# A change to a kernel

A Trainium2 kernel in raw Bass. Each change is traced through the code before it is run; then its result is given, and at the end why.

## The inputs

From the reference program:

~~~python
kernel_name = 'mk_perceiver_d4_seqx_r8_a6d029'
~~~

The reference program's inputs, by name, type and shape:

~~~text
x: float32 [32, 32, 128]
ctx_1024: float32 [32, 257, 128]
fside_Bx16xSxS2_0: float32 [32, 16, 32, 257]
mask_BxS2_bk1: bool [32, 257]
L0_xattn_Wk: float32 [128, 128]
L0_xattn_Wv: float32 [128, 128]
L0_xattn_bv: float32 [128]
L0_xattn_Wq: float32 [128, 128]
L0_xattn_bq: float32 [128]
L0_xattn_Wo: float32 [128, 128]
L0_xattn_bo: float32 [128]
L0_attn_Wq: float32 [128, 128]
L0_attn_Wk: float32 [128, 128]
L0_attn_Wv: float32 [128, 128]
L0_attn_Wg: float32 [128, 128]
L0_attn_Wo: float32 [128, 128]
L0_attn_gamma: float32 [128]
L0_attn_beta: float32 [128]
L0_ffn_Wg: float32 [128, 8]
L0_ffn_Ws1: float32 [128, 256]
L0_ffn_Ws3: float32 [128, 256]
L0_ffn_Ws2: float32 [256, 128]
L0_ffn_We1: float32 [8, 128, 256]
L0_ffn_We3: float32 [8, 128, 256]
L0_ffn_We2: float32 [8, 256, 128]
L1_xattn_Wq: float32 [128, 1024]
L1_xattn_Wkv: float32 [128, 2048]
L1_xattn_Wo: float32 [1024, 128]
L1_xattn_bo: float32 [128]
L1_attn_wq: float32 [128, 128]
L1_attn_wk: float32 [32, 128]
L1_attn_wv: float32 [32, 128]
L1_attn_wo: float32 [128, 128]
L1_ffn_gate_w: float32 [128, 4]
L1_ffn_gate_b: float32 [4]
L1_ffn_dp_w1: float32 [128, 64]
L1_ffn_dp_b1: float32 [64]
L1_ffn_dp_w2: float32 [64, 1]
L1_ffn_dp_b2: float32 [1]
L1_ffn_ew1: float32 [4, 128, 256]
L1_ffn_eb1: float32 [4, 256]
L1_ffn_ew2: float32 [4, 256, 128]
L1_ffn_eb2: float32 [4, 128]
L2_xattn_Wq: float32 [128, 128]
L2_xattn_Wk: float32 [128, 128]
L2_xattn_Wv: float32 [128, 128]
L2_xattn_Wo: float32 [128, 128]
L2_xattn_W1: float32 [512, 128]
L2_xattn_b1: float32 [512]
L2_xattn_W2: float32 [128, 512]
L2_xattn_b2: float32 [128]
L2_xattn_g1: float32 [128]
L2_xattn_be1: float32 [128]
L2_xattn_g2: float32 [128]
L2_xattn_be2: float32 [128]
L2_attn_Wq: float32 [128, 128]
L2_attn_bq: float32 [128]
L2_attn_Wk: float32 [128, 128]
L2_attn_bk: float32 [128]
L2_attn_Wv: float32 [128, 128]
L2_attn_bv: float32 [128]
L2_attn_Wo: float32 [128, 128]
L2_attn_bo: float32 [128]
L2_attn_rel_bias: float32 [32, 16]
L2_attn_W1: float32 [128, 128]
L2_attn_b1: float32 [128]
L2_attn_W2: float32 [128, 128]
L2_attn_b2: float32 [128]
L2_ffn_Wg: float32 [4, 128, 4]
L2_ffn_bg: float32 [4, 4]
L2_ffn_W1: float32 [4, 128, 512]
L2_ffn_b1: float32 [4, 512]
L2_ffn_W2: float32 [4, 512, 128]
L2_ffn_b2: float32 [4, 128]
L3_xattn_Wq: float32 [128, 128]
L3_xattn_bq: float32 [128]
L3_xattn_Wk: float32 [128, 128]
L3_xattn_bk: float32 [128]
L3_xattn_Wv: float32 [128, 128]
L3_xattn_bv: float32 [128]
L3_xattn_Wo: float32 [128, 128]
L3_xattn_bo: float32 [128]
L3_attn_W_qkv: float32 [384, 128]
L3_attn_W_proj: float32 [128, 128]
L3_attn_b_proj: float32 [128]
L3_attn_ln_gamma: float32 [128]
L3_attn_ln_beta: float32 [128]
L3_attn_spatial_centers: float32 [128, 2]
L3_ffn_U1: float32 [128, 32]
L3_ffn_V1: float32 [32, 512]
L3_ffn_b1: float32 [512]
L3_ffn_U2: float32 [512, 32]
L3_ffn_V2: float32 [32, 128]
L3_ffn_b2: float32 [128]
~~~

## The kernel

This version passes the check below. Parts that the changes do not touch are left out, as marked.

~~~python
from contextlib import ExitStack
import concourse.bass as bass
from concourse import mybir
F32 = mybir.dt.float32
I32 = mybir.dt.int32
ALU = mybir.AluOpType
ACT = mybir.ActivationFunctionType
AX = mybir.AxisListType.X
P = 128
B = 32
S = 32
NT = B * S // P
TOK = B * S
KEYS = 257
KPAD = 260
H = 16
HG = 4
DK = 8
FQ = P + 1
DH1 = 64
UNIT = 256
# ... lines 22 to 27 stand in the diff
    groups = {
# ... lines 29 to 66 left out
    def up(self, name, k=1):
        self.n[name] = self.n.get(name, 0) + k
        return self.value(name)
# ... lines 70 to 83 left out
def perceiver(nc, ctxT, ctxN, fside, mask, wpack, wrows, l1x_w, units, relb, x_in, out):
    ctx = ExitStack()
    with ctx:
        def sb(name, shape, dt=F32):
# ... lines 88 to 95 left out
        ZT = sb("ZT", [P, TOK])
        OT = sb("OT", [P, TOK])
        ACC = sb("ACC", [P, NT, P])
        ACCB = sb("ACCB", [P, NT, P])
        CTX = sb("CTX", [P, 2, 2592])
        WB = sb("WB", [P, 2, WCOLS])
# ... lines 102 to 104 left out
        SM = sb("SM", [P, 1456])
# ... lines 106 to 111 stand in the diff
        def w(name):
            a, n = SPANS[name]
            return W[:, a:a + n]
        def row(name):
            return RB[:, ROWS.index(name), :]
        def rows_t(name, nt=NT):
            return row(name).unsqueeze(1).broadcast_to([P, nt, P])
        def flat_rows(name):
            return row(name).unsqueeze(1).broadcast_to([P, NT, P])
        def col(name, n=1):
            a = SPANS["cols"][0] + COLS[name]
            return W[:, a:a + n]
        def ar(a, n):
            return AR[:, a:a + n]
# ... lines 126 to 128 left out
        names = """act_ran dve_ran pool_ran
# ... lines 130 to 147 left out
            ck_ready ck_taken ck_taken_d ck_taken_p cq_ready cq_taken  cv_ready cv_taken c_vb_ready
# ... lines 149 to 155 stand in the diff
        l0_at = lambda s: CTX[:, s % 6, 0:l0_size] if s % 6 < 2 else ar(7172 + l0_size * (s % 6 - 2), l0_size)
# ... lines 157 to 159 left out
        l0_qp = ar(0, TOK)
        l0_qt = ar(TOK, TOK)
        l0_p = [ar(2048 + KEYS * k, KEYS) for k in range(4)]
# ... lines 163 to 199 left out
        x_u = ar(10004, 96).rearrange("p (h n) -> p h n", h=3)
# ... lines 201 to 206 stand in the diff
        c_last = SM[0:32, 924:1052]
# ... lines 208 to 212 left out
        c_q = ar(0, TOK)
# ... lines 214 to 223 left out
        c_rt = ACCB[:, 0:4, :].rearrange("p t n -> p (t n)")
# ... lines 225 to 227 left out
        r_by_bucket = ACCB[:, 0, :].rearrange("p (m k) -> p m k", m=4)
# ... lines 229 to 242 stand in the diff
        tile_of = lambda a: lambda t: a[:, t, :]
# ... lines 244 to 246 left out
        f_pt = ar(3072, TOK)
# ... lines 248 to 264 left out
        def _(sp):
            seen = Tally(sp)
            sp.dma_start(X[:, :, :], x_in).then_inc(sig["x_landed"], 16)
            a, cols = SPANS["group_first"]
            sp.dma_start(W[:, a:a + cols], wpack[:, a:a + cols]).then_inc(sig["w_first"], 16)
            sp.dma_start(c_last, ctxN[:, 2 * P:KEYS, 0:P].rearrange("b j f -> b (j f)"))\
                .then_inc(sig["last_landed"], 16)
            def load_units(layer, trips=1):
                u0, nu = FF_UNITS[layer]
                if seen.n.get("down_ready"):
                    sp.wait_ge(sig["down_ready"], seen.up("down_ready", 0))
                def load(u, q, free):
                    if free:
                        sp.wait_ge(sig["down_ready"], seen.up("down_ready", 2))
# ... lines 279 to 303 left out
            def l0_load(s):
                if s >= 6:
                    sp.wait_ge(sig["l0s_u"], s - 5)
                if s >= L0_TURNED:
                    src = ctxT[4 * s:4 * s + 4, :, :].rearrange("j p k -> p j k")
                    sp.dma_start(l0_cT[s], src).then_inc(sig[f"keys_landed{s - L0_TURNED}"], 16)
                src = ctxN[4 * s:4 * s + 4, 0:2 * P, :].rearrange("j (p c) f -> p j (c f)", c=2)
                sp.dma_start(l0_cn[s].rearrange("p j c f -> p j (c f)"), src)                    .then_inc(sig[f"l0_rows_landed{s % 6}"], 16)
            for s in range(L0X_STEPS):
                l0_load(s)
            sp.wait_ge(sig["w_l0"], 16)
            load_units("l0f")
            def l1_load(b, k, free):
                if free:
                    sp.wait_ge(sig["yu_ready"], seen.up("yu_ready"))
                    sp.wait_ge(sig["yl_ready"], seen.up("yl_ready"))
                d = sig[f"ctx_landed{k}"]
                sp.dma_start(c_T[k], ctxT[bass.ds(b, 1), :, :].rearrange("j p k -> (j p) k")).then_inc(d, 16)
                src = ctxN[bass.ds(b, 1), 0:2 * P, :].rearrange("j (c p) f -> (j p) c f", c=2)
                sp.dma_start(c_N[k], src).then_inc(d, 16)
                src = ctxN[bass.ds(b, 1), 2 * P:KEYS, :].rearrange("j p f -> (j p) f").broadcast_to([P, FQ])
                sp.dma_start(y_last[k], src).then_inc(d, 16)
# ... lines 326 to 328 left out
            sp.wait_ge(sig["l0s_u"], L0X_STEPS)
# ... lines 330 to 333 left out
            def x_load(b, k, free, with_bias):
                if free:
                    sp.wait_ge(sig["xmax"], seen.up("xmax", 2))
                    sp.wait_ge(sig["xs_ready"], seen.up("xs_ready", 2))
                d = sig[f"ctx_landed{k}"]
                sp.dma_start(c_T[k], ctxT[bass.ds(b, 1), :, :].rearrange("j p k -> (j p) k")).then_inc(d, 16)
                if with_bias:
                    src = fside[bass.ds(b, 1), :, :].rearrange("j (g p) k -> (j p) g k", g=HG)
                    sp.dma_start(c_F[k], src).then_inc(d, 16)
# ... lines 343 to 349 left out
            sp.wait_ge(sig["yu_ready"], seen.up("yu_ready", 0))
            x_loads(True)
            load_units("l2x")
            def kv_load(b0, n, name):
                slot = kv_slot(b0)
                dst = CTX[:, :, :].rearrange("p a n -> p (a n)")[:, KPAD * slot:KPAD * (slot + n)]
                sp.dma_start(dst.rearrange("p (j k) -> p j k", j=n), ctxT[b0:b0 + n, :, :].rearrange("j p k -> p j k"))\
                    .then_inc(sig[name], 16)
            sp.wait_ge(sig["xmax"], seen.up("xmax", 0))
# ... lines 359 to 370 stand in the diff
                sp.dma_start(*to_tokens(u)).then_inc(sig["pair_out_landed"], 16)
            load_units("l2f")
            sp.wait_ge(sig["kv_ready"], 48)
            for b in range(LIVE):
                x_load(b, b % 4, b >= 4, False)
            load_units("l3f")
            sp.wait_ge(sig["w_l3"], 16)
            u0, v2 = FF_UNITS["l3f"][0], SPANS["l3f_v2"][0]
            for c in range(4):
                r = slice(32 * c, 32 * c + 32)
                src = units[u0 + c // 2:u0 + c // 2 + 1, 0:32, P * (c % 2):P * (c % 2) + P]
                sp.dma_start(V1R[r, :], src.rearrange("u p n -> (u p) n")).then_inc(sig["rank_landed"], 16)
                if c:
                    sp.dma_start(W[r, v2:v2 + P], wpack[0:32, v2:v2 + P]).then_inc(sig["rank_landed"], 16)
            for a, b, ready, k in ((0, 4, "out_d", 1), (4, 6, "out_a", 1), (6, 8, "out_d", 2)):
                sp.wait_ge(sig[ready], k)
                sp.dma_start(out[:, a:b, :], X[:, a:b, :]).then_inc(sig["out_landed"], 16)
            sp.wait_ge(sig["out_landed"], 48)
        @block.tensor
        def _(pe):
            seen = Tally(pe)
            bank = lambda k: PS[:, k, :]
# ... lines 393 to 402 left out
            def keep_clock(k, times, cols=512):
                for _ in range(times):
                    pe.matmul(PS[:, k, 0:cols], ident, W[:, 0:cols], start=True, stop=True, skip_group_check=True)
            def half_taken(hh):
                name = ("turned_a", "turned_d")[hh]
                pe.wait_ge(sig[name], seen.up(name))
# ... lines 409 to 420 left out
            def project(src, weight, halves=None):
                for t in range(NT):
                    if halves and t % 4 == 0:
                        halves(t // 4)
                    m = pe.matmul(PS[:, 6 + t // 4, 128 * (t % 4):128 * (t % 4) + 128],
                                  src[:, P * t:P * t + P], weight, start=False, stop=True, skip_group_check=True)
                    if t % 4 == 3:
                        m.then_inc(sig["proj_ready"], 1)
# ... lines 429 to 431 left out
                def up(q, hh, first=False):
                    if hh == 0:
                        pe.wait_ge(sig[f"unit_landed{q}"], seen.up(f"unit_landed{q}", 16))
                    for c in range(2):
                        if not first:
                            pe.wait_ge(sig["h_ready"], seen.up("h_ready"))
                        m = pe.matmul(bank(2 * c), WB[:, q, 128 * c:128 * c + 128],
                                      src[:, 512 * hh:512 * hh + 512], start=True, stop=True)
                        if gated:
                            m = pe.matmul(bank(2 * c + 1), WB[:, q, UNIT + 128 * c:UNIT + 128 * c + 128],
                                          src[:, 512 * hh:512 * hh + 512], start=True, stop=True)
                        m.then_inc(sig["up_ready"], 1)
# ... lines 444 to 735 left out
            def taken(*names):
                for name in names:
                    pe.wait_ge(sig[name], seen.up(name))
# ... lines 739 to 747 left out
            def c_scores(half, groups, query, causal=False):
                for tt in range(4):
                    for b in range(4):
                        for g in groups:
                            r = slice(32 * g, 32 * g + 32)
                            n = 16 * half + 4 * tt + b
                            m = pe.matmul(c_out_at(half, b, g)[:, P * tt:P * tt + P], query(n)[r],
                                          c_kb[r, P * n:P * n + P], start=not causal, stop=True,
# ... lines 756 to 762 stand in the diff
                    m = pe.transpose(PS[:, u if to is None else to, P * tt:P * tt + P], c_p[u][:, P * tt:P * tt + P],
# ... lines 764 to 773 left out
            def c_weigh(u):
# ... lines 775 to 786 left out
                if u % 4 == 2:
                    m.then_inc(sig["c_values"], 1)
# ... lines 789 to 809 left out
            def self_attention(q, k, v, o, wrote, causal, bias=None):
# ... lines 811 to 818 left out
                def keys(bank_k, part):
# ... lines 820 to 858 left out
                if bias:
                    pe.wait_ge(sig["bias_ready"], bias)
# ... lines 861 to 872 left out
            def kv_project(b, k):
                pe.matmul(PS[:, k, 0:KEYS], w("l3x_k"), kv_T[kv_slot(b)][:, 0:KEYS], start=True, stop=True)\
                    .then_inc(sig["kv_ready"], 1)
                for c in range(2):
                    m = pe.matmul(PS[:, k + 1, P * c:P * c + P], kv_T[kv_slot(b)][:, P * c:P * c + P], w("l3x_v"),
                                  start=True, stop=True)
                m.then_inc(sig["kv_ready"], 1)
# ... lines 880 to 918 stand in the diff
                c_turn(0)
# ... lines 920 to 960 left out
            def cross(kname, vname, biased, src, bias=None):
# ... lines 962 to 1038 left out
                def x_stored(b):
                    q = b % 2
                    keys = kv_k(b) if b >= LIVE else None
# ... lines 1042 to 1056 left out
                if biased:
                    x_four(first=True)
                    seen.loop(B // 4 - 2, {f"ctx_landed{k}": 32 for k in range(4)} |
                              {"xmax": 8, "xexp": 16, "xsum_spread": 8, "xt_ready": 12} |
                              {k: 4 for k in "xk_taken xv_taken xqb xpt_a xpt_d".split()}, lambda i: x_four())
                    x_four(last=True)
                    x_turn(1, 0, last=True)
                    x_turn(1, 1, last=True)
# ... lines 1065 to 1072 stand in the diff
                    x_turn(1, 1, last=True)
                    x_pv(2, values=kv_v(B - 2))
                    x_pv(3, values=kv_v(B - 1))
                seen.up("xt_ready", 3)
                seen.up("xmax", 2 if biased else 2 * B)
                if bias:
                    pe.wait_ge(sig["bias_ready"], bias)
# ... lines 1080 to 1094 left out
            wide(2, w("l2a_q"), XNT, True).then_inc(sig["lin_ready"], 1)
            wide(4, w("l2a_k"), XNT).then_inc(sig["lin_ready"], 1)
            wide(6, w("l2a_v"), XNT).then_inc(sig["lin_ready"], 1)
            pair_attention()
            pe.wait_ge(sig["c_pt_taken"], 16)
            pe.wait_ge(sig["sum_ready"], 1)
# ... lines 1101 to 1122 stand in the diff
                turn(XN) if r == 0 else turn(ACC, "down_used")
                src = XNT if r == 0 else ZT
                def gates():
                    for t in range(NT):
                        m = pe.matmul(PS[:, 6, 4 * t:4 * t + 4], src[:, P * t:P * t + P],
# ... lines 1128 to 1133 stand in the diff
            pe.wait_ge(sig["w_l3"], 16)
# ... lines 1135 to 1137 left out
            project(OT, w("l3x_o"))
            keep_clock(2, 1)
            self_attention("l3a_q", "l3a_k", 1, "l3a_o", 5, False, 10)
            turn(XN)
            for hh in range(2):
                half_taken(hh)
                pe.matmul(bank(2 + hh), VW[:, 3, :], XNT[:, 512 * hh:512 * hh + 512], start=True, stop=True)\
                    .then_inc(sig["lin_ready"], 1)
# ... lines 1146 to 1156 left out
            pe.wait_ge(sig["rank_landed"], 16 * 7)
# ... lines 1158 to 1197 left out
        def _(act):
            seen = Tally(act)
            def f(o, i, fn=ACT.Identity, **k):
                return act.activation(o, i, fn, **k)
# ... lines 1202 to 1232 left out
            def ff(layer, gates=None, between=None):
                gated, fn, _ = LAYERS_FF[layer]
                nu = FF_UNITS[layer][1]
                def half(q, hh, landed=False):
# ... lines 1237 to 1244 left out
                    for c in range(2):
# ... lines 1246 to 1248 left out
                        f(f_h[hh][:, c, :], PS[:, 2 * c, :], fn,
                                 bias=WB[:, q, 3 * UNIT + c:3 * UNIT + c + 1]).then_inc(sig["h_ready"], 1)
# ... lines 1251 to 1437 left out
            def c_weighed(half):
                act.wait_ge(sig["c_values"], seen.up("c_values"))
                act.copy(c_un[half], PS[:, 4 * half, :]).then_inc(sig["c_un_taken"], 1)
                act.wait_ge(sig["c_un_taken"], seen.up("c_un_taken"))
            def self_attention(scale, second_norm=False):
                norm(carried_tile, XN)
                turned(XNT[:, :])
                if second_norm:
                    act.wait_ge(sig["second_var"], 1)
                    f(second, second, ACT.Sqrt, bias=eps_col).then_inc(sig["second_std"], 1)
# ... lines 1448 to 1451 left out
                for half in range(2):
# ... lines 1453 to 1457 left out
                    f(c_q[:, 512 * half:512 * half + 512], PS[:, 4, :], scale=scale).then_inc(sig["cq_taken"], 1)
# ... lines 1459 to 1462 left out
                for hh, name in enumerate(("x_half_a", "x_half_d")):
                    act.copy(flat(X)[:, 512 * hh:512 * hh + 512], PS[:, 6 + hh, :]).then_inc(sig[name], 1)
# ... lines 1465 to 1493 left out
            def entropy():
                act.wait_ge(sig["gate_entropy"], seen.up("gate_entropy"))
                f(g_z[:, 2, :], g_z[:, 1, :], ACT.Exp, scale=-1.0).then_inc(sig["gate_act"], 1)
                act.wait_ge(sig["gate_act"], seen.up("gate_act"))
# ... lines 1498 to 1506 stand in the diff
                    act.wait_ge(sig["xk_ready"], seen.up("xk_ready"))
                    f(x_k[k % 2], PS[:, 0, 0:KEYS], bias=col(bk) if bk else 0.0).then_inc(sig["xk_taken"], 1)
# ... lines 1509 to 1559 left out
            turned(ZT[:, :], LAYERS_FF["l2x"][1], scale=z_scale, bias=z_shift)
# ... lines 1561 to 1564 left out
            act.wait_ge(sig["lin_ready"], seen.up("lin_ready"))
# ... lines 1566 to 1590 stand in the diff
                name = "ck_taken" if h else "act_ran"
# ... lines 1592 to 1603 left out
            act.wait_ge(sig["c_out"], 4)
# ... lines 1605 to 1619 stand in the diff
                f(g_e[:, 0:32], g_e[:, 0:32], ACT.Exp).then_inc(sig["gate_act"], 1)
                act.wait_ge(sig["gate_act"], seen.up("gate_act"))
                prepare(LAYERS_FF["l2f"][1])
            for r in range(4):
                turned(XNT[:, :] if r == 0 else ZT[:, :], LAYERS_FF["l2f"][1])
# ... lines 1625 to 1631 left out
            act.wait_ge(sig["lin_ready"], seen.up("lin_ready"))
            seen.up("lin_ready")
            act.copy(f_pt[:, 0:512], PS[:, 2, :]).then_inc(sig["lin_taken"], 1)
            act.wait_ge(sig["lin_taken"], seen.up("lin_taken"))
            for hh in range(2):
                for c in range(4):
                    act.wait_ge(sig["up_ready"], seen.up("up_ready"))
                    f(r_h[hh][c], PS[:, r_up[hh][c], :], LAYERS_FF["l3f"][1],
                      bias=WB[:, c // 2, 3 * UNIT + c % 2:3 * UNIT + c % 2 + 1]).then_inc(sig["h_ready"], 1)
                    act.wait_ge(sig["h_ready"], seen.up("h_ready"))
            act.wait_ge(sig["down_ready"], seen.up("down_ready", 2))
            act.copy(ZT[:, 512:768], PS[:, 5, 0:256]).then_inc(sig["turned_a"], 1)
            act.wait_ge(sig["turned_a"], seen.up("turned_a"))
            act.wait_ge(sig["proj_ready"], 2 * 9 + 2)
            act.copy(flat(X)[:, 512:768], PS[:, 7, 0:256]).then_inc(sig["out_a"], 1)
            act.wait_ge(sig["out_a"], 1)
        @block.vector
        def _(dve):
            seen = Tally(dve)
            def tt(o, a, b, op):
                return dve.tensor_tensor(o, a, b, op)
# ... lines 1653 to 1725 left out
                dve.tensor_reduce(g_m, rk, AX, ALU.add).then_inc(sig["dve_ran"], 1)
# ... lines 1727 to 1735 left out
                dve.tensor_reduce(g_m, gl, AX, ALU.max).then_inc(sig["dve_ran"], 1)
# ... lines 1737 to 1739 left out
            def ff(layer, into=ACC, middle=None):
                gated, _, weighed = LAYERS_FF[layer]
                u0, nu = FF_UNITS[layer]
                def hidden(hh):
# ... lines 1744 to 1895 left out
                dve.tensor_scalar(lq[:, t4, :], PS[:, b4, 0:256], 0.0, None, ALU.max).then_inc(sig["dve_ran"], 1)
# ... lines 1897 to 1907 left out
            dve.tensor_reduce(r1, qk.rearrange("p (m d) -> p m d", d=DK), AX, ALU.add).then_inc(sig["dve_ran"], 1)
# ... lines 1909 to 1913 left out
            dve.tensor_reduce(r2, qs.rearrange("p (m d) -> p m d", d=DK), AX, ALU.add).then_inc(sig["dve_ran"], 1)
            dve.wait_ge(sig["dve_ran"], seen.up("dve_ran"))
            dve.tensor_scalar(r2, r2, 1e-6, None, ALU.add).then_inc(sig["dve_ran"], 1)
# ... lines 1917 to 1939 left out
            dve.tensor_copy(g_l, g_e).then_inc(sig["dve_ran"], 1)
            dve.wait_ge(sig["dve_ran"], seen.up("dve_ran"))
            rank_gates(8, w("rank_low8"))
            dve.tensor_scalar(g_rank, g_rank, 2.0, None, ALU.is_lt).then_inc(sig["dve_ran"], 1)
# ... lines 1944 to 1946 left out
                dve.tensor_scalar(f_w[:, :, 0:8], f_w[:, :, 0:8], 1.0 / 3.0, None, ALU.mult).then_inc(sig["dve_ran"], 1)
# ... lines 1948 to 1955 left out
            dve.tensor_scalar(y_hi, MK[:, :, :], 10.0, -5.0, ALU.mult, ALU.add).then_inc(sig["dve_ran"], 1)
# ... lines 1957 to 2015 left out
                dve.tensor_reduce(c_max[u], src, AX, ALU.max).then_inc(sig["dve_ran"], 1)
# ... lines 2017 to 2043 left out
            def c_values(k, halves=(0, 1)):
                for half in halves:
                    dve.wait_ge(sig["cv_ready"], seen.up("cv_ready"))
                    dve.transpose(c_vc[:, 512 * half:512 * half + 512], PS[:, k + half, :]).then_inc(sig["cv_taken"], 1)
                    dve.wait_ge(sig["cv_taken"], seen.up("cv_taken"))
            def attend(pairs=False, then=None):
                if not pairs:
# ... lines 2051 to 2058 left out
                    c_values(2)
                    seen.up("x_half_d")
                    if then:
                        then()
# ... lines 2063 to 2069 stand in the diff
                c_sums(7)
                c_close(1, pairs)
# ... lines 2072 to 2090 left out
            dve.tensor_scalar(z(1), z(0), -1.0, None, ALU.mult).then_inc(sig["dve_ran"], 1)
# ... lines 2092 to 2094 left out
            dve.tensor_scalar(z(0), z(0), 0.0, None, ALU.max).then_inc(sig["dve_ran"], 1)
# ... lines 2096 to 2099 left out
            dve.tensor_scalar(z(0), z(0), 0.5, 1.0 / 1.5, ALU.subtract, ALU.mult).then_inc(sig["dve_ran"], 1)
            dve.wait_ge(sig["dve_ran"], seen.up("dve_ran"))
            dve.tensor_scalar(z(0), z(0), 0.0, 1.0, ALU.max, ALU.min).then_inc(sig["dve_ran"], 1)
            dve.wait_ge(sig["dve_ran"], seen.up("dve_ran"))
            dve.tensor_scalar(z(0), z(0), 3.0, 1.0, ALU.mult, ALU.add).then_inc(sig["dve_ran"], 1)
            dve.wait_ge(sig["dve_ran"], seen.up("dve_ran"))
            dve.tensor_scalar(z(1), z(0), 1.5, 1.0, ALU.is_ge, ALU.add).then_inc(sig["dve_ran"], 1)
            dve.wait_ge(sig["dve_ran"], seen.up("dve_ran"))
            dve.tensor_scalar(z(4), z(0), 2.5, None, ALU.is_gt).then_inc(sig["dve_ran"], 1)
# ... lines 2109 to 2111 left out
            dve.tensor_scalar(z(4), z(0), 3.5, None, ALU.is_ge).then_inc(sig["dve_ran"], 1)
# ... lines 2113 to 2116 left out
            tt(rk, rk, z(1).unsqueeze(2).broadcast_to([P, NT, 4]), ALU.is_lt).then_inc(sig["dve_ran"], 1)
# ... lines 2118 to 2130 left out
            def cross(biased, bv):
                dve.wait_ge(sig["last_ready"], seen.up("last_ready"))
                if biased:
                    dve.tensor_copy(z_scale, PS[:, 7, P:P + 1]).then_inc(sig["dve_ran"], 1)
                    dve.tensor_copy(z_shift, PS[:, 7, 2 * P:2 * P + 1]).then_inc(sig["dve_ran"], 1)
# ... lines 2136 to 2220 left out
                if bv:
                    dve.tensor_scalar(OT[:, :], OT[:, :], col(bv), None, ALU.add).then_inc(sig["x_out"], 1)
# ... lines 2223 to 2232 left out
            tt(flat(ACC), PSF[:, 3072:4096], flat_rows("l2x_b2"), ALU.add).then_inc(sig["acc_ready"], 1)
# ... lines 2234 to 2247 left out
            stats(tile_of(X), range(4, NT))
# ... lines 2249 to 2269 stand in the diff
            seen.up("dve_ran")
            for h in (2, 3):
                name = "ck_taken_d" if h == 3 else "dve_ran"
# ... lines 2273 to 2291 stand in the diff
                if hh == 0:
# ... lines 2293 to 2302 left out
            dve.tensor_copy(flat(ACC), flat(XN)).then_inc(sig["dve_ran"], 1)
# ... lines 2304 to 2314 left out
                dve.tensor_scalar(g_rank[:, 0:32], g_rank[:, 0:32], 2.0, None, ALU.is_lt).then_inc(sig["dve_ran"], 1)
# ... lines 2316 to 2336 left out
                dve.wait_ge(sig["second_root"], 1)
# ... lines 2338 to 2344 stand in the diff
            dve.tensor_copy(ZT[:, 0:512], PS[:, 4, :]).then_inc(sig["down_used"], 1)
# ... lines 2346 to 2349 left out
            dve.tensor_copy(ZT[:, 768:1024], PS[:, 4, 0:256]).then_inc(sig["down_used"], 1)
# ... lines 2351 to 2355 left out
        def _(pool):
# ... lines 2357 to 2364 left out
            def bias(name):
# ... lines 2366 to 2375 left out
            for g in ("l0", "l1", "l2", "l3"):
                a, cols = SPANS["group_" + g]
                if g == "l1":
                    pool.dma_start(RB[:, 1:, :], wrows[:, 1:, :].rearrange("a r n -> (a) r n")
                                   .broadcast_to([P, len(ROWS) - 1, P])).then_inc(sig["rows_landed"], 16)
# ... lines 2381 to 2385 left out
            for j in range(4):
                pool.dma_start(r_raw[32 * j:32 * j + 32], relb.broadcast_to([32, 512])).then_inc(sig["relb_landed"], 16)
# ... lines 2388 to 2539 left out
            bias("l2x_be2")
# ... lines 2541 to 2543 left out
            pool.wait_ge(sig["z_scaled"], 1)
# ... lines 2545 to 2560 stand in the diff
                pool.tensor_scalar(keys[:, :, h], of, w("mask4")[:, h:h + 1], None, ALU.mult)\
                    .then_inc(sig["ck_taken_p" if h == 3 else "pool_ran"], 1)
                if h < 3:
                    seen.up("pool_ran")
            pool.wait_ge(sig["ck_taken_p"], 1)
# ... lines 2566 to 2572 stand in the diff
                    pool.wait_ge(sig["turned"], 2 * 16)
                    pool.tensor_tensor(X[:, :, :], X[:, :, :], ACC[:, :, :], ALU.add).then_inc(sig["sum_ready"], 1)
# ... lines 2575 to 2577 left out
            bias("l3x_bo")
            spread(True)
            normed(16)
            pool.tensor_tensor(x_shift, row("l3a_lnb"), row("l3a_bp"), ALU.add).then_inc(sig["pool_ran"], 1)
# ... lines 2582 to 2600 left out
def kernel(**inputs):
# ... lines 2602 to 2608 left out
    def put(name, m):
        at, n = SPANS[name]
        m = np.asarray(m)
        wp[:m.shape[0], at:at + m.shape[1]] = m
# ... lines 2613 to 2634 left out
    put("l1f_gate", a["L1_ffn_gate_w"])
    put("l1f_dp1", a["L1_ffn_dp_w1"])
    put("l1f_dp2", a["L1_ffn_dp_w2"])
    for c in "qkvo":
        put("l2x_" + c, a["L2_xattn_W" + c].T)
        put("l3x_" + c, a["L3_xattn_W" + c].T)
    by_feature = np.arange(P).reshape(16, 8).T.reshape(-1)
# ... lines 2642 to 2648 stand in the diff
    put("onehot", np.tile(one_hot_buckets().reshape(32, 1024), (4, 1)))
    put("l2f_gate", np.concatenate(list(a["L2_ffn_Wg"]), 1))
    for i, c in enumerate("qkv"):
        put("l3a_" + c, a["L3_attn_W_qkv"][128 * i:128 * i + 128].T)
    put("l3a_o", a["L3_attn_W_proj"].T)
    put("l3f_u1", a["L3_ffn_U1"])
    put("l3f_v2", a["L3_ffn_V2"])
# ... lines 2656 to 2745 left out
~~~

## The check

Each version is built for the chip and then run in the instruction-level simulator with its race detector on. The run must end, and the outputs must be finite and agree with the reference within bounds. A version can fail by a data race, a semaphore race, a deadlock, NaN or inf, wrong values, a read of memory that it has not written, or a refusal by the build. The simulator fills memory that was never written with NaN and refuses most reads of bytes that still belong to an earlier tile. The race detector takes semaphore waits and drains, with what follows from them, as order. Queue order serves between TensorE's matmuls and transposes, except in the row-tile case below; on another engine it does not order a compute instruction's write after an earlier compute instruction's read, whatever the distance. It also counts as data races, when nothing orders them, two engines on one PSUM bank and 32-partition quadrant, reads included; two matmuls from different row tiles of one tiling mode into one bank and quadrant; and two Pool instructions in which different Q7 cores both read or both write the same 16 partitions, the cores being counted from each operand's start partition. A wait on an engine's compute instruction covers its earlier compute instructions. Most reads of SBUF or PSUM bytes last written under another tensor's name are refused, padding included.

## Change 1, to the kernel above

~~~diff
--- before.py
+++ after.py
@@ -22,6 +22,7 @@
 WCOLS = 3 * UNIT + 2
 LN_EPS = 1e-5
 LIVE = 8
+KV_EARLY = 8
 KV = 513
 L0X_STEPS = B // 4
 def weight_plan():
@@ -106,6 +107,8 @@
         AR = sb("AR", [P, 24624])
         MK = sb("MK", [P, 3, B], I32)
         VW = sb("VW", [P, 4, P])
+        dram = nc.dram_tensor("pair_dram", (3, P, TOK), F32, kind="Internal").ap()
+        pair_dram = [dram[k] for k in range(3)]
         V1R = sb("V1R", [P, P])
         PS = ctx.enter_context(nc.psum_tensor("PS", [P, 8, 512], F32))
         PSF = PS[:, :, :].rearrange("p b n -> p (b n)")
@@ -149,7 +152,7 @@
             c_scores c_shift c_exp c_rec c_turned c_pt_taken c_values c_un_taken c_spread c_rec_turned c_rec_taken c_select c_out
             second_var second_std second_root
             kv_ready kv_taken kv_taken_a
-            pair_staged pair_staged_d pair_v pair_q pair_landed pair_out_landed pair_pool bias_turned bias_taken_r rank_landed""".split()
+            pair_staged pair_staged_d pair_sent pair_sent_k pair_landed pair_v pair_out_landed pair_out_pool bias_turned rank_landed""".split()
         sig = {n: ctx.enter_context(nc.semaphore(n)) for n in names}
         block = ctx.enter_context(nc.Block())
         l0_size = 4 * KPAD + 8 * FQ
@@ -201,6 +204,11 @@
         x_at = lambda g: 256 * (g % 2) + P * (g // 2)
         x_bank = lambda g: 2 + 2 * (g % 2) + g // 2
         kv_T = [CTX[:, :, :].rearrange("p a n -> p (a n)")[:, KPAD * j:KPAD * j + KPAD] for j in range(19)]
+        kv_order = [20 + n for n in range(12)] + [LIVE + n for n in range(12)]
+        kv_bank = lambda m: 2 * (m % 3) if m < 12 else 2 + 2 * (m % 2)
+        def kv_counts(m):
+            d = 2 * KV_EARLY + (2 * (m + 1) if m < 6 else 12 + min(m - 5, 6))
+            return d, 0 if m < 6 else m - 5 if m < 12 else 6 + 2 * (m - 11)
         kv_slot = lambda b: b - 20 if b >= 20 else b + 4 if b < 15 else b - 15
         kv_k = lambda b: ar(12312 + KV * (b - LIVE), KEYS)
         kv_v = lambda b: ar(12312 + KV * (b - LIVE) + KEYS, 256).rearrange("p (c n) -> p c n", c=2)
@@ -229,14 +237,15 @@
         r_small = ACCB[:, 1, 0:32]
         second = SM[:, 728:736]
         x_shift = Y[:, 0, :]
-        c_v = ar(17408, TOK)
-        c_tokens = ar(2048, 3072)
-        c_pairs = ar(14336, 3072)
-        staged = lambda k: c_tokens.rearrange("p (u k x) -> p k u x", u=H, k=3)[:, k]
-        pair_part = lambda k: c_pairs.rearrange("p (c k m) -> p k m c", c=H, k=3)[:, k]
-        def to_pairs(u):
-            return (c_pairs[DK * u:DK * u + DK, :].rearrange("i (c y) -> i c y", c=H),
-                    c_tokens[:, 192 * u:192 * u + 192])
+        c_wide = ar(1024, P)
+        c_tokens = [ar(a, TOK) for a in (2048, 3072, 6144)]
+        c_pairs = [ar(14336 + TOK * k, TOK) for k in range(3)]
+        pair_part = lambda k: c_pairs[k].rearrange("p (c m) -> p m c", c=H)
+        def sent(k):
+            return pair_dram[k], c_tokens[k]
+        def to_pairs(k):
+            return (c_pairs[k].rearrange("p (c x) -> p c x", c=H),
+                    pair_dram[k].rearrange("(i c) (u x) -> u i c x", c=H, u=H))
         def to_tokens(u):
             return ZT[:, 64 * u:64 * u + 64], OT[DK * u:DK * u + DK, :].rearrange("i (c x) -> i c x", c=H)
         flat = lambda a: a[:, :, :].rearrange("p t n -> p (t n)")
@@ -359,12 +368,21 @@
             sp.wait_ge(sig["xs_ready"], seen.up("xs_ready", 0))
             kv_load(20, 12, "keys_landed0")
             kv_load(8, 7, "keys_landed1")
+            sp.wait_ge(sig["pair_staged"], 1)
+            sp.dma_start(*sent(0)).then_inc(sig["pair_sent"], 16)
+            sp.wait_ge(sig["pair_staged_d"], 1)
+            sp.dma_start(*sent(1)).then_inc(sig["pair_sent_k"], 16)
+            sp.wait_ge(sig["pair_sent"], 16)
+            sp.dma_start(*to_pairs(0)).then_inc(sig["pair_landed"], 16)
             sp.wait_ge(sig["pair_staged"], 2)
-            sp.wait_ge(sig["pair_staged_d"], 1)
-            for u in (8, 9, 10, 11, 12, 13):
-                sp.dma_start(*to_pairs(u)).then_inc(sig["pair_landed"], 16)
-            sp.wait_ge(sig["pair_landed"], 16 * 11)
-            sp.wait_ge(sig["kv_ready"], 24)
+            sp.dma_start(*sent(2)).then_inc(sig["pair_sent"], 16)
+            sp.wait_ge(sig["pair_sent_k"], 16)
+            sp.dma_start(*to_pairs(1)).then_inc(sig["pair_landed"], 16)
+            sp.wait_ge(sig["pair_sent"], 32)
+            sp.dma_start(*to_pairs(2)).then_inc(sig["pair_v"], 16)
+            sp.wait_ge(sig["pair_landed"], 32)
+            sp.wait_ge(sig["pair_v"], 16)
+            sp.wait_ge(sig["kv_ready"], 2 * KV_EARLY)
             kv_load(15, 5, "keys_landed2")
             sp.wait_ge(sig["c_out"], seen.up("c_out", 4))
             for u in range(6, 11):
@@ -756,7 +774,8 @@
                                           skip_group_check=True)
                 m.then_inc(sig["c_scores"], len(groups))
             def c_values(k, v, source):
-                pe.matmul(bank(k), VW[:, v, :], source, start=True, stop=True).then_inc(sig["cv_ready"], 1)
+                to = bank(k).rearrange("p (m c) -> p m c", c=H) if len(source.shape) == 3 else bank(k)
+                pe.matmul(to, VW[:, v, :], source, start=True, stop=True).then_inc(sig["cv_ready"], 1)
             def c_turn(u, to=None):
                 pe.wait_ge(sig["c_exp"], seen.up("c_exp"))
                 for tt in range(4):
@@ -880,39 +899,43 @@
             def kv_early():
                 pe.wait_ge(sig["w_l3"], 16)
                 pe.wait_ge(sig["keys_landed0"], 32)
-                for n in range(12):
+                for n in range(KV_EARLY):
                     if n == 0:
                         pe.wait_ge(sig["pair_staged"], 1)
                     elif n == 1:
                         pe.wait_ge(sig["pair_staged_d"], 1)
+                        pe.matmul(PS[:, 1, 0:P], w("l2a_w1"), w("l2a_w2"), start=True, stop=True)
+                        pe.matmul(PS[:, 1, P:2 * P], c_wide, w("l2a_w2"), start=True, stop=True)\
+                            .then_inc(sig["lin_ready"], 1)
                     else:
                         pe.wait_ge(sig["kv_taken"], 2 * n - 2)
-                    kv_project(20 + n, 2 + 2 * (n % 2))
-            def kv_late():
-                pe.wait_ge(sig["keys_landed1"], 32)
-                pe.wait_ge(sig["keys_landed2"], 32)
-                for n in range(12):
-                    if 3 <= n < 9:
-                        pe.wait_ge(sig["kv_taken"], 24 + 2 * (n - 2))
-                    elif n >= 9:
-                        pe.wait_ge(sig["kv_taken"], 36 + n - 8)
-                        pe.wait_ge(sig["kv_taken_a"], n - 8)
-                    kv_project(8 + n, 2 * (n % 3))
+                    kv_project(kv_order[n], 2 + 2 * (n % 2))
+            def kv_late(first, last):
+                if first == 0:
+                    pe.wait_ge(sig["keys_landed1"], 32)
+                for m in range(first, last):
+                    if kv_order[KV_EARLY + m] == 15:
+                        pe.wait_ge(sig["keys_landed2"], 32)
+                    if m >= 3:
+                        d, a = kv_counts(m - 3 if m < 12 else m - 2)
+                        pe.wait_ge(sig["kv_taken"], d)
+                        if a:
+                            pe.wait_ge(sig["kv_taken_a"], a)
+                    kv_project(kv_order[KV_EARLY + m], kv_bank(m))
             def pair_attention():
                 query = lambda n: c_q[:, 32 * n:32 * n + 32]
                 for tt in range(4):
                     m = pe.transpose(PS[:, 0, P * tt:P * tt + P], r_table[:, P * tt:P * tt + P], ident)
                 m.then_inc(sig["bias_turned"], 1)
                 kv_early()
-                pe.wait_ge(sig["pair_v"], 1)
-                c_values(6, 2, c_v[:, 0:512])
-                taken("ck_taken", "ck_taken_d", "bias_taken_r")
-                pe.wait_ge(sig["kv_taken"], 24)
+                taken("ck_taken", "ck_taken_d")
+                pe.wait_ge(sig["kv_taken"], 2 * KV_EARLY)
                 c_scores(0, (0, 1), query)
                 c_scores(0, (2, 3), query)
-                pe.wait_ge(sig["pair_v"], 2)
-                c_values(7, 2, c_v[:, 512:1024])
-                taken("ck_taken", "ck_taken_p", "pair_q")
+                pe.wait_ge(sig["pair_v"], 16)
+                for half in range(2):
+                    c_values(6 + half, 2, pair_part(2)[:, 32 * half:32 * half + 32, :])
+                taken("ck_taken", "ck_taken_p")
                 c_scores(1, (0, 1), query)
                 taken("cv_taken", "cv_taken")
                 c_scores(1, (2, 3), query)
@@ -1065,8 +1088,6 @@
                     x_pv(2)
                     x_pv(3, last=True)
                 else:
-                    pe.wait_ge(sig["kv_taken"], 24 + 18)
-                    pe.wait_ge(sig["kv_taken_a"], 6)
                     for b in range(B):
                         x_stored(b)
                     x_turn(1, 0, last=True)
@@ -1101,22 +1122,19 @@
             carry(ACC)
             out_taken(0)
             out_taken(1)
-            kv_late()
+            kv_late(0, 10)
             pe.wait_ge(sig["pair_out_landed"], 16 * 11)
-            pe.wait_ge(sig["pair_pool"], 16 * (5 + H - 11))
+            pe.wait_ge(sig["pair_out_pool"], 16 * (H - 11))
             project(ZT, w("l2a_o"))
+            kv_late(10, 12)
             turn(Z)
-            for hh in range(2):
-                half_taken(hh)
-                pe.matmul(bank(2 + hh), w("l2a_w1"), ZT[:, 512 * hh:512 * hh + 512], start=True, stop=True)\
-                    .then_inc(sig["lin_ready"], 1)
             pe.wait_ge(sig["acc_ready"], 2)
             carry(ACC)
+            project(ZT, w("l2a_w1"), half_taken)
+            kv_late(12, 16)
             def hidden(hh):
                 name = ("lin_taken", "lin_taken_d")[hh]
                 pe.wait_ge(sig[name], seen.up(name))
-            project(OT, w("l2a_w2"), hidden)
-            keep_clock(4, 6)
             seen.up("norm_act", 4)
             seen.up("norm_ready", 4)
             def moe_round(r):
@@ -1128,6 +1146,8 @@
                                       w("l2f_gate")[:, 4 * r:4 * r + 4], start=True, stop=True)
                     m.then_inc(sig["gate_mm"], 1)
                 ff("l2f", src, gates, close=r == 3)
+            pe.wait_ge(sig["kv_taken"], kv_counts(15)[0])
+            pe.wait_ge(sig["kv_taken_a"], kv_counts(15)[1])
             for r in range(4):
                 moe_round(r)
             keep_clock(2, 2)
@@ -1498,9 +1518,13 @@
                 f(g_z[:, 3, :], g_z[:, 2, :], ACT.Ln, bias=SM[:, 500:501]).then_inc(sig["gate_act"], 1)
                 act.wait_ge(sig["gate_act"], seen.up("gate_act"))
             ff("l1f", between=entropy)
-            def kv_take(n):
-                act.wait_ge(sig["kv_ready"], 24 + 2 * n + 2)
-                act.copy(kv_v(8 + n), PS[:, 2 * (n % 3) + 1, 0:256].rearrange("p (c n) -> p c n", c=2))\
+            def kv_take(m, keys=False):
+                n = KV_EARLY + m
+                if keys:
+                    act.wait_ge(sig["kv_ready"], 2 * n + 1)
+                    f(kv_k(kv_order[n]), PS[:, kv_bank(m), 0:KEYS], bias=col("l3x_bk")).then_inc(sig["kv_taken_a"], 1)
+                act.wait_ge(sig["kv_ready"], 2 * n + 2)
+                act.copy(kv_v(kv_order[n]), PS[:, kv_bank(m) + 1, 0:256].rearrange("p (c n) -> p c n", c=2))\
                     .then_inc(sig["kv_taken_a"], 1)
             def cross(bk):
                 def x_keys(k):
@@ -1566,25 +1590,24 @@
             for k in (0, 2):
                 if k:
                     act.wait_ge(sig["lin_ready"], seen.up("lin_ready", 2))
-                f(staged(k), PSF[:, TOK + TOK * k:2 * TOK + TOK * k].rearrange("p (u x) -> p u x", u=H),
-                  bias=col("l2a_b" + "qkv"[k])).then_inc(sig["pair_staged"], 1)
+                f(c_tokens[k], PSF[:, TOK + TOK * k:2 * TOK + TOK * k], bias=col("l2a_b" + "qkv"[k]))\
+                    .then_inc(sig["pair_staged"], 1)
                 act.wait_ge(sig["pair_staged"], seen.up("pair_staged"))
-            act.wait_ge(sig["pair_staged_d"], 1)
-            for u in (0, 1, 2, 3, 4):
-                act.dma_start(*to_pairs(u)).then_inc(sig["pair_landed"], 16)
             act.wait_ge(sig["bias_turned"], 1)
-            act.copy(c_rt, PS[:, 0, :]).then_inc(sig["bias_taken_r"], 1)
-            act.wait_ge(sig["bias_taken_r"], 1)
-            act.wait_ge(sig["pair_landed"], 16 * 11)
-            act.wait_ge(sig["pair_pool"], 16 * 5)
+            act.copy(c_rt, PS[:, 0, :]).then_inc(sig["act_ran"], 1)
+            act.wait_ge(sig["act_ran"], seen.up("act_ran"))
+            act.wait_ge(sig["lin_ready"], seen.up("lin_ready"))
+            act.copy(w("l2a_w1"), PS[:, 1, 0:P]).then_inc(sig["act_ran"], 1)
+            act.wait_ge(sig["act_ran"], seen.up("act_ran"))
+            act.wait_ge(sig["pair_landed"], 32)
             dst = c_kb[:, 0:2048].rearrange("p (n h m c) -> p h n m c", n=16, h=4, m=2)
             of = pair_part(1)[:, 0:32, :].rearrange("p (n m) c -> p n m c", m=2)
             for h in (0, 1):
                 name = "ck_taken" if h else "act_ran"
                 f(dst[:, h], of, scale=w("mask4")[:, h:h + 1]).then_inc(sig[name], 1)
                 act.wait_ge(sig[name], seen.up(name))
-            act.copy(c_q[:, 512:1024].rearrange("p (m c) -> p m c", c=H), pair_part(0)[:, 32:64, :])                .then_inc(sig["pair_q"], 1)
-            act.wait_ge(sig["pair_q"], 1)
+            act.copy(c_q[:, 512:1024].rearrange("p (m c) -> p m c", c=H), pair_part(0)[:, 32:64, :])                .then_inc(sig["act_ran"], 1)
+            act.wait_ge(sig["act_ran"], seen.up("act_ran"))
             dst = c_kb[:, 2048:4096].rearrange("p (n h m c) -> p h n m c", n=16, h=4, m=2)
             of = pair_part(1)[:, 32:64, :].rearrange("p (n m) c -> p n m c", m=2)
             for h in (0, 1):
@@ -1605,15 +1628,15 @@
             for u in range(0, 6):
                 act.dma_start(*to_tokens(u)).then_inc(sig["pair_out_landed"], 16)
             prepare(ACT.Sqrt)
-            for n in range(6, 12):
-                kv_take(n)
+            for m in range(6, 10):
+                kv_take(m)
             norm(carried_tile, Z, 0.0)
+            for m in range(10, 12):
+                kv_take(m)
             turned(ZT[:, :])
-            act.wait_ge(sig["lin_ready"], seen.up("lin_ready"))
-            seen.up("lin_ready")
-            f(OT[:, 0:512], PS[:, 2, :], bias=col("l2a_b1")).then_inc(sig["lin_taken"], 1)
-            act.wait_ge(sig["lin_taken"], seen.up("lin_taken"))
             norm(carried_tile, Y, 0.0)
+            for m in range(12, 16):
+                kv_take(m, True)
             norm(tile_of(X), XN)
             def gate_exp():
                 act.wait_ge(sig["gate_shift"], seen.up("gate_shift"))
@@ -2063,7 +2086,7 @@
                 for u in range(8):
                     c_shift(u)
                     if pairs and u == 0:
-                        c_values(6, (1,))
+                        c_values(6)
                     if u:
                         c_sums(u - 1)
                 c_close(0, pairs)
@@ -2249,21 +2272,26 @@
             moments(1)
             second_tiles(tile_of(X), XN)
             turned(XNT[:, :])
+            dve.tensor_copy(c_wide, col("l2a_b1").broadcast_to([P, P])).then_inc(sig["dve_ran"], 1)
+            dve.wait_ge(sig["dve_ran"], seen.up("dve_ran"))
             dve.wait_ge(sig["lin_ready"], 6 + 2)
-            dve.tensor_scalar(staged(1), PSF[:, 2048:3072].rearrange("p (u x) -> p u x", u=H), col("l2a_bk"), None,
-                              ALU.add).then_inc(sig["pair_staged_d"], 1)
+            dve.tensor_scalar(c_tokens[1], PSF[:, 2048:3072], col("l2a_bk"), None, ALU.add)\
+                .then_inc(sig["pair_staged_d"], 1)
             dve.wait_ge(sig["pair_staged_d"], 1)
-            def kv_take(b, n, k, values=True):
+            def kv_take(n, k, values=True):
+                b = kv_order[n]
                 dve.wait_ge(sig["kv_ready"], 2 * n + 1)
                 dve.tensor_scalar(kv_k(b), PS[:, k, 0:KEYS], col("l3x_bk"), None, ALU.add).then_inc(sig["kv_taken"], 1)
                 if values:
                     dve.wait_ge(sig["kv_ready"], 2 * n + 2)
                     dve.tensor_copy(kv_v(b), PS[:, k + 1, 0:256].rearrange("p (c n) -> p c n", c=2))\
                         .then_inc(sig["kv_taken"], 1)
-            for n in range(12):
-                kv_take(20 + n, n, 2 + 2 * (n % 2))
-            dve.wait_ge(sig["pair_landed"], 16 * 11)
-            dve.wait_ge(sig["pair_pool"], 16 * 5)
+            for n in range(KV_EARLY):
+                kv_take(n, 2 + 2 * (n % 2))
+            dve.wait_ge(sig["lin_ready"], 6 + 4)
+            tt(row("l2a_b2"), row("l2a_b2"), PS[:, 1, P:2 * P], ALU.add).then_inc(sig["dve_ran"], 1)
+            seen.up("dve_ran")
+            dve.wait_ge(sig["pair_landed"], 32)
             dst = c_kb[:, 0:2048].rearrange("p (n h m c) -> p h n m c", n=16, h=4, m=2)
             of = pair_part(1)[:, 0:32, :].rearrange("p (n m) c -> p n m c", m=2)
             dve.tensor_copy(c_q[:, 0:512].rearrange("p (m c) -> p m c", c=H), pair_part(0)[:, 0:32, :])                .then_inc(sig["dve_ran"], 1)
@@ -2273,19 +2301,16 @@
                 dve.tensor_scalar(dst[:, h], of, w("mask4")[:, h:h + 1], None, ALU.mult)\
                     .then_inc(sig[name], 1)
                 dve.wait_ge(sig[name], seen.up(name))
-            c_values(6, (0,))
             attend(True)
-            for n in range(12):
-                kv_take(8 + n, 12 + n, 2 * (n % 3), n < 6)
+            for m in range(10):
+                kv_take(KV_EARLY + m, kv_bank(m), m < 6)
             layernorm(carried_tile, Z, True)
+            for m in range(10, 12):
+                kv_take(KV_EARLY + m, kv_bank(m), False)
             turned(ZT[:, :])
             dve.wait_ge(sig["norm_act"], 4 * 12)
             tt(ACC[:, :, :], Z[:, :, :], rows_t("l2a_b2"), ALU.add).then_inc(sig["acc_ready"], 1)
             dve.wait_ge(sig["acc_ready"], seen.up("acc_ready"))
-            dve.wait_ge(sig["lin_ready"], 6 + 3 + 2)
-            dve.tensor_scalar(OT[:, 512:1024], PS[:, 3, :], col("l2a_b1"), None, ALU.add)\
-                .then_inc(sig["lin_taken_d"], 1)
-            dve.wait_ge(sig["lin_taken_d"], seen.up("lin_taken_d"))
             layernorm(carried_tile, Y, True)
             for hh in range(2):
                 s = slice(512 * hh, 512 * hh + 512)
@@ -2338,7 +2363,7 @@
             attend(then=second_root)
             layernorm(carried_tile, XN, True)
             turned(XNT[:, :], True)
-            dve.wait_ge(sig["lin_ready"], 6 + 3 + 2 + 2)
+            dve.wait_ge(sig["lin_ready"], 6 + 4 + 2)
             dve.tensor_copy(f_pt[:, 512:1024], PS[:, 3, :]).then_inc(sig["lin_taken_d"], 1)
             dve.wait_ge(sig["lin_taken_d"], seen.up("lin_taken_d"))
             dve.wait_ge(sig["down_ready"], seen.up("down_ready"))
@@ -2545,16 +2570,7 @@
             normed(11)
             pool.tensor_tensor(ACC[:, :, :], XN[:, :, :], rows_t("l2a_bo"), ALU.add).then_inc(sig["sum_ready"], 1)
             pool.wait_ge(sig["sum_ready"], 1)
-            pool.wait_ge(sig["pair_staged"], 2)
-            pool.wait_ge(sig["pair_staged_d"], 1)
-            for u in (6, 7, 5, 14, 15):
-                pool.dma_start(*to_pairs(u)).then_inc(sig["pair_pool"], 16)
-            pool.wait_ge(sig["pair_landed"], 16 * 11)
-            pool.wait_ge(sig["pair_pool"], 16 * 5)
-            for half in range(2):
-                pool.tensor_copy(c_v[:, 512 * half:512 * half + 512].rearrange("p (m c) -> p m c", c=H),
-                                 pair_part(2)[:, 32 * half:32 * half + 32, :]).then_inc(sig["pair_v"], 1)
-            pool.wait_ge(sig["pair_v"], 2)
+            pool.wait_ge(sig["pair_landed"], 32)
             keys = c_kb[:, 2048:4096].rearrange("p (n h m c) -> p n h m c", n=16, h=4, m=2)
             of = pair_part(1)[:, 32:64, :].rearrange("p (n m) c -> p n m c", m=2)
             for h in (2, 3):
@@ -2566,7 +2582,7 @@
             spread_values()
             pool.wait_ge(sig["c_out"], seen.up("c_out", 2))
             for u in range(11, H):
-                pool.dma_start(*to_tokens(u)).then_inc(sig["pair_pool"], 16)
+                pool.dma_start(*to_tokens(u)).then_inc(sig["pair_out_pool"], 16)
             normed(14)
             for r in range(4):
                 if r == 3:
@@ -2642,7 +2658,7 @@
     for c in "qkv":
         put("l2a_" + c, a["L2_attn_W" + c].T[:, by_feature])
     put("l2a_o", a["L2_attn_Wo"].T[by_feature])
-    put("l2a_w1", a["L2_attn_W1"].T)
+    put("l2a_w1", a["L2_attn_W1"])
     put("l2a_w2", a["L2_attn_W2"].T)
     put("head_mask", (p[:, None] // 32 == (p[None, :] % 32) // 8).astype(f))
     put("fold", (p[:, None] % 32 == np.arange(32)[None, :]).astype(f))
~~~

### Trace

1. The diff in order.
 - KV_EARLY = 8 replaces the early count of 12.
 - A DRAM scratch `pair_dram` (3 × 128 × 1024) is added.
 - Semaphores: pair_sent and pair_sent_k are new, pair_out_pool takes over the out DMAs, and bias_taken_r, pair_q and pair_pool go.
 - kv_order, kv_bank and kv_counts are added.
 - c_wide, c_tokens and c_pairs get new ranges in AR; sent and to_pairs now go through DRAM.
 - SP: three sends and three regathers.
 - PE: c_values takes a 3-D source; kv_early gets two matmuls into PSUM bank 1; kv_late is split 0-10, 10-12, 12-16; the two l2a_w1/l2a_w2 stages become one project.
 - ACT: staging into c_tokens, a copy from bank 1 into w("l2a_w1"), kv_take with keys.
 - DVE: c_wide, a `tt` from bank 1 into row l2a_b2, new kv_take loops.
 - Pool: pair DMAs and v copies go.
 - Host: l2a_w1 is no longer transposed.

2. DRAM trip. Does each read follow its write? Q: `pair_staged` >= 1, then sent(0) raises pair_sent to 16, waited on before to_pairs(0). K: `pair_staged_d` >= 1, then pair_sent_k 16 before to_pairs(1). V: `pair_staged` >= 2, sent(2) takes pair_sent to 32, waited on before to_pairs(2). sent(2) is issued after the wait for 16, so the count of 32 has one meaning. pair_landed ends at 32 with two DMAs, and every consumer waits for the total. The Trainium skill's DMA page asks for exactly this: a DMA that reads what another wrote waits for the full completion count.

3. Does the regather give the right layout? DRAM row i*16+c, column u*64+x goes to partition u*8+i, column c*64+x: `(i c) (u x) -> u i c x` against `p (c x) -> p c x`. Formerly, for each u, partitions 8u..8u+7 (i) received (c, y), with y running over k and x. Same map. pair_part(k) as `(c m) -> m c` has 64 m and 16 c, and a half of 32 m gives 512 columns for c_values. The output view `(m c)` has 32 × 16 as well. Shapes agree.

4. Algebra of the merge. A matmul gives lhsT.T @ rhs. lhsT = W1 stored [j, k] and rhs = W2.T [j, n] give sum over j of W1[j,k] W2[n,j], which is W1.T W2.T, the weight that project(ZT, ...) needs. c_wide holds b1[j] in all 128 columns, so the second product is b1 W2.T on every row, added to l2a_b2. Correct values. OT, formerly the middle result, is no longer needed there.

5. lin_ready counts. The three wide calls take it to 7, 8, 9; the new matmul to 10. ACT waits 7, then 9, then 10; DVE waits 6 + 2 and then 6 + 4. The later pair in layer 3 makes 11 and 12: ACT ups twice to 12, DVE waits 6 + 4 + 2 = 12. They agree.

6. c_wide: does PE read it after DVE wrote it? DVE writes it and waits, then increments pair_staged_d; PE waits pair_staged_d >= 1 before both matmuls. Ordered. ACT overwrites w("l2a_w1") after lin_ready 10, which covers both matmuls. Project reads it far later, after PE has waited on ck_taken, an increment ACT makes after the copy.

7. Early kv banks. n = 0 uses banks 2, 3 after pair_staged 1 (PSF 1024:2048); n = 1 uses 4, 5 after pair_staged_d; n = 2 waits kv_taken 2, n = 7 waits 12. DVE takes reach 16, and PE waits 16 before the scores. SP waits kv_ready 16 before replacing slots 0-4, whose keys 20-24 are then projected. No cycle: DVE's takes need nothing from pair_landed.

8. Late kv. kv_order[8..23] is 28-31 and then 8-19. m = 3 waits kv_counts(0) = (18, 0): bank 0 freed by m = 0. m = 9 waits kv_counts(6) = (29, 1). m = 12 goes to bank 2 and waits kv_counts(10) = (33, 5); m = 10 used bank 2. m = 13 goes to 4 and waits kv_counts(11) = (34, 6). m = 15 waits kv_counts(13) = (34, 10), the release of m = 13 on the same bank. ACT finishes at 6 + 8 = 14, equal to kv_counts(15)[1], waited on before the MoE rounds. b = 15 falls at m = 11, where keys_landed2 is awaited. Counts hold.

9. Bank 1, the new shared bank. Who reads it? The two matmuls put their results in one bank: `PS[:, 1, 0:P]` and `PS[:, 1, P:2 * P]`. ACT: `act.wait_ge(sig["lin_ready"], ...)` (10), then `act.copy(w("l2a_w1"), PS[:, 1, 0:P])`. DVE: after eight kv_take calls, `dve.wait_ge(sig["lin_ready"], 6 + 4)`, then `tt(row("l2a_b2"), row("l2a_b2"), PS[:, 1, P:2 * P], ALU.add)`. Both span all 128 partitions, hence the same four quadrants of bank 1.

10. Is ACT's copy ordered before the tt? DVE's last waits before it are kv_ready up to 16 and lin_ready 10, both from PE. PE in kv_early waits on w_l3, keys_landed0, pair_staged 1, pair_staged_d and kv_taken. Of these only pair_staged 1 comes from ACT, and it precedes the copy by several instructions. bias_turned runs from PE to ACT. No increment made after ACT's bank 1 copy is awaited by DVE or PE before the tt.

11. Is the tt ordered before the copy? ACT waits bias_turned, its own act_ran and lin_ready 10, all from PE or itself; the tt increments dve_ran, which ACT does not await there. pair_landed 32 is awaited by both engines only after their bank 1 reads, and comes from SP. Neither direction is ordered. The Trainium skill's PSUM page states that a ScalarE read with a VectorE read of one bank and quadrant collides even at disjoint columns, and the check counts reads too.

12. Other readers of bank 1. PE's scores wait for ck_taken and ck_taken_d, later increments of both engines, so PE's reuse is closed. DVE's elsewhere-paired takes use separate banks: keys on kv_bank, values on kv_bank + 1, so ACT and DVE do not meet there. Later turn banks stand in left-out lines and are not judged.

13. Forecast. Arithmetic, counts, DRAM ordering and bank recycling close. The two bank 1 reads by ACT and DVE remain unordered on every schedule, since no semaphore path joins them. Timing may keep them some way apart, because DVE does eight takes first, but an ordering-based detector should report the bank conflict before any output is compared.

Verdict before the run: it fails with a data race (chance of passing: 8 in 100).

### Result

The version failed with a data race.

~~~text
PsumBankConflict: PSUM bank conflict (core 0): DVE READ(PS) and the earlier Activation READ(PS) both use PSUM bank 1, partitions 0-31, and nothing orders them: the earlier instruction is Activation instruction #542 and engine DVE is only synchronized with Activation instructions through #539.
Prior Instruction I-6707 : ACT TensorCopy wait:S[lin_ready]>=10 out=[dt.float32@W_set+3505:[[6081, 128], [1, 128]]] in=[dt.float32@PS_set+512:[[4096, 128], [1, 128]]]  update:S[act_ran]++1
Current Instruction I-9333 : DVE TensorTensor wait:S[lin_ready]>=10 out=[dt.float32@RB_set+1792:[[3200, 128], [1, 128]]] in=[dt.float32@RB_set+1792:[[3200, 128], [1, 128]], dt.float32@PS_set+640:[[4096, 128], [1, 128]]] op=AluOpType.add  update:S[dve_ran]++1
~~~

## Trying a fix

Steps 9 to 11 found this: the earlier ACT read is `act.copy(w("l2a_w1"), PS[:, 1, 0:P])`, the DVE read is the `tt` at PS+640, both waiting only on lin_ready 10. A third `pair_staged` increment on the copy, awaited by DVE, supplies the order without another semaphore.

~~~diff
--- before.py
+++ after.py
@@ -1598,6 +1598,6 @@
             act.wait_ge(sig["act_ran"], seen.up("act_ran"))
             act.wait_ge(sig["lin_ready"], seen.up("lin_ready"))
-            act.copy(w("l2a_w1"), PS[:, 1, 0:P]).then_inc(sig["act_ran"], 1)
-            act.wait_ge(sig["act_ran"], seen.up("act_ran"))
+            act.copy(w("l2a_w1"), PS[:, 1, 0:P]).then_inc(sig["pair_staged"], 1)
+            act.wait_ge(sig["pair_staged"], seen.up("pair_staged"))
             act.wait_ge(sig["pair_landed"], 32)
             dst = c_kb[:, 0:2048].rearrange("p (n h m c) -> p h n m c", n=16, h=4, m=2)
@@ -2290,4 +2290,5 @@
                 kv_take(n, 2 + 2 * (n % 2))
             dve.wait_ge(sig["lin_ready"], 6 + 4)
+            dve.wait_ge(sig["pair_staged"], 3)
             tt(row("l2a_b2"), row("l2a_b2"), PS[:, 1, P:2 * P], ALU.add).then_inc(sig["dve_ran"], 1)
             seen.up("dve_ran")
~~~

DVE now reads bank 1 only after the ACT copy completes. ACT awaits staging counts 1 and 2 before adding the third, so the waits of SP and PE keep their meaning, and the copy needs nothing that DVE does after the `tt`. The act_ran count falls by one with its tally. A later fault in left-out turn banks or AR ranges could have been hidden; that is the main risk. Chance of passing: 77 in 100.

The patched version passed the check.

The run confirms that the third `pair_staged` increment orders the two reads, and that the counts and the build hold; the patched version was not run on a chip. The patch cures the fault with one needed edge and keeps the whole change. It gives up one overlap: DVE's `tt` now stands behind ACT's V staging and both its copies, `c_rt` included. What follows the `tt` stood behind the V staging already, through `pair_landed` 32 and SP's wait for `pair_staged` 2; only the two copies are new to it. No other printed place needs mending.

## Why change 1 failed

The rule that decides is in the stated check and in the Trainium skill's PSUM page: ScalarE and VectorE may not be on one bank and 32-partition quadrant at once, two reads and disjoint columns included. A shared wait on the producer orders each reader after PE, not one reader after the other. Before the change neither of the two reads existed, and the W1 stage gave each engine a bank of its own, `PS[:, 2, :]` for ACT and `PS[:, 3, :]` for DVE.

On a chip the page measures wrong data and `PSUM_COLLISION` for overlapping reads. Overlap here is possible but not run; the eight `kv_take` calls likely delay DVE.

The trace in hindsight. The forecast was right, and steps 9 to 11 decided it. Recounted, steps 5 and 8 hold: `kv_counts` gives (18, 0), (29, 1), (33, 5), (34, 6), (34, 10) and 14 as written, and `lin_ready` reaches 10 and then 12. The patched version keeps the DRAM trip, the merged weight and the late bank recycling, so its pass settles those doubts for the simulator. Step 12 left the turn banks, in left-out lines, unjudged; the patched run reported no conflict there.

To carry over. When a change packs two results into one PSUM bank, check which engine touches each: accesses by two different engines to the same bank and quadrant, two reads included, need an order that follows from semaphore waits, even at disjoint columns and after the same producer wait.
